# Node-degree table computation folded from its own phase into the setup phase's engine streams

A Trainium2 kernel in raw Bass, reviewed for correctness before it was run.

## The reference

~~~python
import numpy as np
import jax
import jax.numpy as jnp
def _softmax(x, axis=-1):
    return jax.nn.softmax(x, axis=axis)
def _gelu(x):
    return jax.nn.gelu(x, approximate=True)
def _silu(x):
    return jax.nn.silu(x)
def _sigmoid(x):
    return jax.nn.sigmoid(x)
def _layernorm(x, axis=-1, eps=1e-05):
    m = jnp.mean(x, axis=axis, keepdims=True)
    v = jnp.var(x, axis=axis, keepdims=True)
    return (x - m) / jnp.sqrt(v + eps)
def _scatter_add(tgt, idx, src, axis=0):
    return tgt.at[idx].add(src)
def _segment_sum(src, seg, n):
    return jax.ops.segment_sum(src, seg, n)
kernel_name = 'mk_gnn_preln_d4_gnn_r64_d8da99'
def setup_inputs(seed: int=0):
    np.random.seed(seed)
    _w = jnp.asarray
    def _rec_inputs():
        import jax
        import jax.numpy as jnp
        _gk = jax.random.key(seed)
        x = -0.000202 + 1 * jax.random.normal(jax.random.fold_in(_gk, 1), (100000, 128), jnp.float32)
        src = jax.random.randint(jax.random.fold_in(_gk, 2), (25000,), 0, 100000, jnp.int32)
        dst = jnp.minimum((100000 * jax.random.uniform(jax.random.fold_in(_gk, 3), (25000,)) ** 2.0).astype(jnp.int32), 99999)
        _o = jnp.argsort(dst, stable=True)
        src = src[_o]
        dst = dst[_o]
        edge_attr_2 = -0.000414295 + 0.999828 * jax.random.normal(jax.random.fold_in(_gk, 11), (25000, 2), jnp.float32)
        edge_weight = jax.random.uniform(jax.random.fold_in(_gk, 13), (25000,), jnp.float32, 0.0, 0.999999)
        return (x, src, dst, edge_attr_2, edge_weight)
    x, src, dst, edge_attr_2, edge_weight = _rec_inputs()
    def _L0_gnn_setup():
        import jax, jax.numpy as jnp
        import numpy as np
        N_NODES = 50000
        N_EDGES = 25000
        D_FEAT = 128
        key = jax.random.key(seed)
        k1, k2, k3 = jax.random.split(key, 3)
        x = jax.random.normal(k1, (N_NODES, D_FEAT), dtype=jnp.float32)
        edge_index = jax.random.randint(k2, (2, N_EDGES), 0, N_NODES, dtype=jnp.int64)
        edge_attr = jax.random.uniform(k3, (N_EDGES,), dtype=jnp.float32)
        return {'x': x, 'edge_index': edge_index, 'edge_attr': edge_attr}
    _L0_gnn_all = _L0_gnn_setup()
    _L0_gnn_in = {k: v for k, v in _L0_gnn_all.items() if k in ()}
    del _L0_gnn_all
    def _L1_gnn_setup():
        import jax, jax.numpy as jnp
        import numpy as np
        N_NODES = 100000
        N_EDGES = 25000
        D_IN = 128
        D_HID = 128
        def _sage_conv(x, src, dst, W_l, W_r, b, num_nodes):
            msgs = x[src]
            agg = jax.ops.segment_sum(msgs, dst, num_segments=num_nodes)
            deg = jax.ops.segment_sum(jnp.ones((src.shape[0],), x.dtype), dst, num_segments=num_nodes)
            agg = agg / jnp.maximum(deg, 1.0)[:, None]
            return agg @ W_l.T + b + x @ W_r.T
        key = jax.random.key(seed)
        ks = jax.random.split(key, 8)
        s = 1.0 / np.sqrt(D_IN)
        return {'x': jax.random.normal(ks[0], (N_NODES, D_IN), dtype=jnp.float32), 'edge_index': jax.random.randint(ks[1], (2, N_EDGES), 0, N_NODES, dtype=jnp.int64), 'W1_l': jax.random.uniform(ks[2], (D_HID, D_IN), jnp.float32, -s, s), 'W1_r': jax.random.uniform(ks[3], (D_HID, D_IN), jnp.float32, -s, s), 'b1': jnp.zeros((D_HID,), jnp.float32), 'W2_l': jax.random.uniform(ks[4], (D_HID, D_HID), jnp.float32, -s, s), 'W2_r': jax.random.uniform(ks[5], (D_HID, D_HID), jnp.float32, -s, s), 'b2': jnp.zeros((D_HID,), jnp.float32)}
    _L1_gnn_all = _L1_gnn_setup()
    _L1_gnn_in = {k: v for k, v in _L1_gnn_all.items() if k in ('W1_l', 'W1_r', 'b1', 'W2_l', 'W2_r', 'b2')}
    del _L1_gnn_all
    def _L2_gnn_setup():
        import jax, jax.numpy as jnp
        import numpy as np
        N_NODES = 50000
        N_EDGES = 12500
        IN_DIM = 128
        OUT_DIM = 128
        EDGE_DIM = 2
        LN_EPS = 1e-05
        key = jax.random.key(seed)
        ks = jax.random.split(key, 8)
        s = lambda fan_in: 1.0 / np.sqrt(fan_in)
        x = jax.random.normal(ks[0], (N_NODES, IN_DIM), dtype=jnp.float32)
        edge_attr = jax.random.normal(ks[1], (N_EDGES, EDGE_DIM), dtype=jnp.float32)
        mW1 = jax.random.normal(ks[2], (2 * IN_DIM + EDGE_DIM, OUT_DIM), dtype=jnp.float32) * s(2 * IN_DIM + EDGE_DIM)
        mb1 = jnp.zeros((OUT_DIM,), jnp.float32)
        mW2 = jax.random.normal(ks[3], (OUT_DIM, OUT_DIM), dtype=jnp.float32) * s(OUT_DIM)
        mb2 = jnp.zeros((OUT_DIM,), jnp.float32)
        uW1 = jax.random.normal(ks[4], (IN_DIM + OUT_DIM, OUT_DIM), dtype=jnp.float32) * s(IN_DIM + OUT_DIM)
        ub1 = jnp.zeros((OUT_DIM,), jnp.float32)
        uW2 = jax.random.normal(ks[5], (OUT_DIM, OUT_DIM), dtype=jnp.float32) * s(OUT_DIM)
        ub2 = jnp.zeros((OUT_DIM,), jnp.float32)
        gamma = jnp.ones((OUT_DIM,), jnp.float32)
        beta = jnp.zeros((OUT_DIM,), jnp.float32)
        edge_index = jax.random.randint(ks[6], (2, N_EDGES), 0, N_NODES, dtype=jnp.int64 if jax.config.jax_enable_x64 else jnp.int32)
        return {'x': x, 'edge_attr': edge_attr, 'mW1': mW1, 'mb1': mb1, 'mW2': mW2, 'mb2': mb2, 'uW1': uW1, 'ub1': ub1, 'uW2': uW2, 'ub2': ub2, 'gamma': gamma, 'beta': beta, 'edge_index': edge_index}
    _L2_gnn_all = _L2_gnn_setup()
    _L2_gnn_in = {k: v for k, v in _L2_gnn_all.items() if k in ('mW1', 'mb1', 'mW2', 'mb2', 'uW1', 'ub1', 'uW2', 'ub2', 'gamma', 'beta')}
    del _L2_gnn_all
    def _L3_gnn_setup():
        import jax, jax.numpy as jnp
        import numpy as np
        N_NODES = 50000
        N_EDGES = 12500
        D = 128
        key = jax.random.key(seed)
        ks = jax.random.split(key, 6)
        x = jax.random.normal(ks[0], (N_NODES, D), dtype=jnp.float32)
        edge_index = jax.random.randint(ks[1], (2, N_EDGES), 0, N_NODES, dtype=jnp.int64)
        s = 1.0 / np.sqrt(D)
        W_self = jax.random.uniform(ks[2], (D, D), jnp.float32, -s, s)
        b_self = jax.random.uniform(ks[3], (D,), jnp.float32, -s, s)
        W_neighbor = jax.random.uniform(ks[4], (D, D), jnp.float32, -s, s)
        b_neighbor = jax.random.uniform(ks[5], (D,), jnp.float32, -s, s)
        return {'x': x, 'edge_index': edge_index, 'W_self': W_self, 'b_self': b_self, 'W_neighbor': W_neighbor, 'b_neighbor': b_neighbor}
    _L3_gnn_all = _L3_gnn_setup()
    _L3_gnn_in = {k: v for k, v in _L3_gnn_all.items() if k in ('W_self', 'b_self', 'W_neighbor', 'b_neighbor')}
    del _L3_gnn_all
    return {'x': x, 'src': src, 'dst': dst, 'edge_attr_2': edge_attr_2, 'edge_weight': edge_weight, 'L1_gnn_W1_l': _L1_gnn_in['W1_l'], 'L1_gnn_W1_r': _L1_gnn_in['W1_r'], 'L1_gnn_b1': _L1_gnn_in['b1'], 'L1_gnn_W2_l': _L1_gnn_in['W2_l'], 'L1_gnn_W2_r': _L1_gnn_in['W2_r'], 'L1_gnn_b2': _L1_gnn_in['b2'], 'L2_gnn_mW1': _L2_gnn_in['mW1'], 'L2_gnn_mb1': _L2_gnn_in['mb1'], 'L2_gnn_mW2': _L2_gnn_in['mW2'], 'L2_gnn_mb2': _L2_gnn_in['mb2'], 'L2_gnn_uW1': _L2_gnn_in['uW1'], 'L2_gnn_ub1': _L2_gnn_in['ub1'], 'L2_gnn_uW2': _L2_gnn_in['uW2'], 'L2_gnn_ub2': _L2_gnn_in['ub2'], 'L2_gnn_gamma': _L2_gnn_in['gamma'], 'L2_gnn_beta': _L2_gnn_in['beta'], 'L3_gnn_W_self': _L3_gnn_in['W_self'], 'L3_gnn_b_self': _L3_gnn_in['b_self'], 'L3_gnn_W_neighbor': _L3_gnn_in['W_neighbor'], 'L3_gnn_b_neighbor': _L3_gnn_in['b_neighbor']}
def reference(x, src, dst, edge_attr_2, edge_weight, L1_gnn_W1_l, L1_gnn_W1_r, L1_gnn_b1, L1_gnn_W2_l, L1_gnn_W2_r, L1_gnn_b2, L2_gnn_mW1, L2_gnn_mb1, L2_gnn_mW2, L2_gnn_mb2, L2_gnn_uW1, L2_gnn_ub1, L2_gnn_uW2, L2_gnn_ub2, L2_gnn_gamma, L2_gnn_beta, L3_gnn_W_self, L3_gnn_b_self, L3_gnn_W_neighbor, L3_gnn_b_neighbor):
    import jax
    import jax.numpy as jnp
    def _L0_gnn_ref(x, edge_index, edge_attr):
        import jax, jax.numpy as jnp
        import numpy as np
        N_NODES = 50000
        N_EDGES = 25000
        D_FEAT = 128
        row, col = (edge_index[0], edge_index[1])
        num_nodes = x.shape[0]
        deg = jax.ops.segment_sum(jnp.ones_like(edge_attr), row, num_segments=num_nodes)
        deg_inv_sqrt = jnp.where(deg > 0, deg ** (-0.5), 0.0)
        w = deg_inv_sqrt[row] * edge_attr * deg_inv_sqrt[col]
        w = jnp.where(row == col, 0.0, w)
        agg = jax.ops.segment_sum(w[:, None] * x[col], row, num_segments=num_nodes)
        out = agg + (deg_inv_sqrt * deg_inv_sqrt)[:, None] * x
        return out
    def _L1_gnn_ref(x, edge_index, W1_l, W1_r, b1, W2_l, W2_r, b2):
        import jax, jax.numpy as jnp
        import numpy as np
        N_NODES = 100000
        N_EDGES = 25000
        D_IN = 128
        D_HID = 128
        def _sage_conv(x, src, dst, W_l, W_r, b, num_nodes):
            msgs = x[src]
            agg = jax.ops.segment_sum(msgs, dst, num_segments=num_nodes)
            deg = jax.ops.segment_sum(jnp.ones((src.shape[0],), x.dtype), dst, num_segments=num_nodes)
            agg = agg / jnp.maximum(deg, 1.0)[:, None]
            return agg @ W_l.T + b + x @ W_r.T
        src, dst = (edge_index[0], edge_index[1])
        n = x.shape[0]
        h = jax.nn.relu(_sage_conv(x, src, dst, W1_l, W1_r, b1, n))
        h = jax.nn.relu(_sage_conv(h, src, dst, W2_l, W2_r, b2, n))
        return h
    def _L2_gnn_ref(x, edge_attr, mW1, mb1, mW2, mb2, uW1, ub1, uW2, ub2, gamma, beta, edge_index):
        import jax, jax.numpy as jnp
        import numpy as np
        N_NODES = 50000
        N_EDGES = 12500
        IN_DIM = 128
        OUT_DIM = 128
        EDGE_DIM = 2
        LN_EPS = 1e-05
        num_nodes = x.shape[0]
        src, dst = (edge_index[0], edge_index[1])
        msg_in = jnp.concatenate([x[src], x[dst], edge_attr], axis=-1)
        msgs = jnp.maximum(msg_in @ mW1 + mb1, 0.0) @ mW2 + mb2
        agg = jax.ops.segment_sum(msgs, dst, num_segments=num_nodes)
        cnt = jax.ops.segment_sum(jnp.ones((dst.shape[0],), x.dtype), dst, num_segments=num_nodes)
        agg = agg / jnp.clip(cnt, 1.0)[:, None]
        upd_in = jnp.concatenate([x, agg], axis=-1)
        upd = jnp.maximum(upd_in @ uW1 + ub1, 0.0) @ uW2 + ub2
        upd = upd + x
        mu = jnp.mean(upd, axis=-1, keepdims=True)
        var = jnp.mean(jnp.square(upd - mu), axis=-1, keepdims=True)
        return (upd - mu) * jax.lax.rsqrt(var + LN_EPS) * gamma + beta
    def _L3_gnn_ref(x, edge_index, W_self, b_self, W_neighbor, b_neighbor):
        import jax, jax.numpy as jnp
        import numpy as np
        N_NODES = 50000
        N_EDGES = 12500
        D = 128
        num_nodes = x.shape[0]
        src = edge_index[0]
        dst = edge_index[1]
        gathered = x[dst]
        seg_sum = jax.ops.segment_sum(gathered, src, num_segments=num_nodes)
        counts = jax.ops.segment_sum(jnp.ones_like(src, dtype=x.dtype), src, num_segments=num_nodes)
        mean = seg_sum / jnp.maximum(counts, 1.0)[:, None]
        x_self = x @ W_self.T + b_self
        neigh = mean @ W_neighbor.T + b_neighbor
        neigh = jnp.where((counts > 0)[:, None], neigh, 0.0)
        return jax.nn.relu(x_self + neigh)
    edge_index = jnp.stack([src, dst])
    h = jnp.maximum(_layernorm(x, axis=-1), 0.0)
    x = x + _L0_gnn_ref(h, edge_index, edge_weight)
    h = jnp.maximum(_layernorm(x, axis=-1), 0.0)
    x = x + _L1_gnn_ref(h, edge_index, L1_gnn_W1_l, L1_gnn_W1_r, L1_gnn_b1, L1_gnn_W2_l, L1_gnn_W2_r, L1_gnn_b2)
    h = jnp.maximum(_layernorm(x, axis=-1), 0.0)
    x = x + _L2_gnn_ref(h, edge_attr_2, L2_gnn_mW1, L2_gnn_mb1, L2_gnn_mW2, L2_gnn_mb2, L2_gnn_uW1, L2_gnn_ub1, L2_gnn_uW2, L2_gnn_ub2, L2_gnn_gamma, L2_gnn_beta, edge_index)
    h = jnp.maximum(_layernorm(x, axis=-1), 0.0)
    x = x + _L3_gnn_ref(h, edge_index, L3_gnn_W_self, L3_gnn_b_self, L3_gnn_W_neighbor, L3_gnn_b_neighbor)
    return x
_drawn_inputs = setup_inputs
def setup_inputs(seed=0):
    import zlib
    import numpy as np
    out = dict(_drawn_inputs(seed))
    spreads = {'L1_gnn_b1': (0.0, 0.295),
     'L1_gnn_b2': (0.0, 0.1),
     'L2_gnn_mb1': (0.0, 0.8),
     'L2_gnn_mb2': (0.0, 0.552),
     'L2_gnn_ub1': (0.0, 0.1),
     'L2_gnn_ub2': (0.0, 0.1),
     'L2_gnn_gamma': (1.0, 0.2),
     'L2_gnn_beta': (0.0, 0.1)}
    factors = {'edge_attr_2': 7.258, 'L3_gnn_b_self': 3.343, 'L3_gnn_b_neighbor': 6.151}
    for name, (base, spread) in spreads.items():
        noise = np.random.default_rng([zlib.crc32(name.encode()), seed]).standard_normal(out[name].shape)
        drawn = base * np.exp(spread * noise) if base else spread * noise
        out[name] = jnp.asarray(drawn.astype(out[name].dtype))
    for name, factor in factors.items():
        out[name] = (out[name] * factor).astype(out[name].dtype)
    return out
~~~

## The kernel before

This version passed the check below.

Parts that the change does not touch are left out, as marked.

~~~python
import concourse.bass as bass
from concourse import mybir
from concourse.bass import DynSlice
from contextlib import ExitStack
F32, I32 = mybir.dt.float32, mybir.dt.int32
BF16, F16 = mybir.dt.bfloat16, mybir.dt.float16
ALU = mybir.AluOpType
ACT = mybir.ActivationFunctionType
N, E, D = 100000, 25000, 128
P = 128
T = 4
CH = P * T
U = 2
HALF = P * U
G = 5
NCH = -(-E // (G * CH)) * G
RD = NCH // G
EP = NCH * CH
PAD = EP - E
LOW = 400
HIGH = 126
NT = 2 * HIGH * LOW
DUMP = -(-(N + PAD) // P) * P
ZR = -(-(DUMP + CH) // (P * NCH))
R = P * NCH * ZR
S = 2
EPS = 1e-5
EARLIER = 1024.0
W1, W2, WT = 144, 272, 400
WS = 144
KS, KD, EW, DISD, INVD, INVS, SKS, SKD, EA = 0, 4, 8, 12, 16, 20, 24, 28, 32
RF = 40
DENSE = {"gcn": (11,) * 6, "sage1": (10,) * 3, "sage2": (10,) * 5, "mlp": (10,) * 2, "mean": (10,) * 3}
PARTS = [rounds for stage in DENSE.values() for rounds in stage]
# ... lines 35 to 39 left out
VECTOR, SCALAR, TENSOR, GPSIMD, SYNC = "vector", "scalar", "tensor", "gpsimd", "sync"
TIMES = {
# ... lines 42 to 240 left out
HANDOFF = {VECTOR: 120, SCALAR: 130, TENSOR: 200, GPSIMD: 2300, SYNC: 2300}
LANDED = 2800
AHEAD = ("fetch", "get_keys", "get_xs", "get_h", "get_x", "get_g", "get_side")
PATIENCE = 100
# ... lines 245 to 346 left out
LN = (("stats", VECTOR, 790), ("mean_var", VECTOR, 310), ("std", SCALAR, 205), ("rstd", VECTOR, 95),
# ... lines 348 to 358 left out
def norm_vector(nc, dve, done, at, i, pre, name, b, x):
# ... lines 360 to 365 left out
    if name == pre + "rstd":
        dve.wait_ge(done, at.before(i, name))
        nc.vector.reciprocal(b.rs[:, :], b.sd[:, :]).then_inc(done, 1)
    if name == pre + "shift":
        dve.wait_ge(done, at.before(i, name))
        nc.vector.scalar_tensor_tensor(out=b.sh[:, :], in0=b.mv[:, :, 0], scalar=-1.0, in1=b.rs[:, :],
                                       op0=ALU.mult, op1=ALU.mult).then_inc(done, 1)
def norm_scalar(nc, act, done, at, i, pre, name, b, eps, out, x, func):
    if name == pre + "std":
        act.wait_ge(done, at.before(i, name))
        nc.scalar.activation(b.sd[:, :], b.mv[:, :, 1], ACT.Sqrt, bias=eps).then_inc(done, 1)
    if name == pre + "norm":
        act.wait_ge(done, at.before(i, name))
# ... lines 379 to 416 left out
class Tables:
    def __init__(self, nc):
        def dram(name, shape, dt):
            return nc.dram_tensor(name, shape, dt, kind="Internal").ap()
# ... lines 421 to 442 left out
class Consts:
    def __init__(self, sb):
# ... lines 445 to 456 left out
        self.mask = sb("mask", [P, U, HALF], BF16)
        self.gidx = sb("gidx", [P, NCH, 2 * T], I32)
        self.rec = sb("rec", [P, NCH, RF], F32)
        self.leads = sb("leads", [P, NCH, T], I32)
        self.leadd = sb("leadd", [P, NCH, T], I32)
def fill_rows(eng, table, a, b, row, filled, c, z=0, rows=ZR):
    to = table[:, a:b].rearrange("(c p z) f -> c p z f", p=P, z=ZR)[c][:, z:z + rows, :]
# ... lines 464 to 469 left out
def setup_phase(nc, k, tb, inp, hist):
    with ExitStack() as ctx:
        def sb(name, shape, dt):
            return ctx.enter_context(nc.sbuf_tensor(name, shape, dt))
        def sem(name):
            return ctx.enter_context(nc.semaphore(name))
        NE = NCH * T
# ... lines 477 to 481 left out
        bsplit = sb("bsplit", [5, 3, D], BF16)
        keyI = sb("keyI", [P, 2, NCH, T], I32)
        gidx, rec = k.gidx, k.rec
        ewt = sb("ewt", [P, NCH, T], F32)
        keyF = sb("keyF", [P, 2, NE], F32)
        quoI = sb("quoI", [P, 2, NE], I32)
        quo = sb("quo", [P, 2, NE], F32)
        rest = sb("rest", [P, 2, NE], F32)
        under = sb("under", [P, 2, NE], F32)
        fix = sb("fix", [P, 2, NE], F32)
        neq = sb("neq", [P, NCH, T], F32)
        spare = sb("spare", [P, NCH, T], F32)
        parts = sb("parts", [P, NCH, 4 * T], F32)
        iota = sb("iota", [P, LOW], F16)
        zh = sb("zh", [P, LOW], F16)
        hi = [sb(f"hi{c}", [P, 2 * T, 2 * HIGH], F16) for c in range(S)]
        lo = [sb(f"lo{c}", [P, 2 * T, LOW], F16) for c in range(S)]
        xs = [sb(f"xs{c}", [P, T, D], F32) for c in range(G)]
        tps = ctx.enter_context(nc.psum_tensor("tps", [P, 2, 512], F32))
        kps = ctx.enter_context(nc.psum_tensor("kps", [P, 4, P], F32))
        krows = sb("krows", [P, 4, P], F32)
        zero_set, const_set, memzero = sem("zero_set"), sem("const_set"), sem("memzero")
        padded, index_in, edges_in, weights_in = sem("padded"), sem("index_in"), sem("edges_in"), sem("weights_in")
        bias_in, split_out, split_in, rows_in = sem("bias_in"), sem("split_out"), sem("split_in"), sem("rows_in")
        filled, linked = sem("filled"), sem("linked")
        turned, rows_set, rows_out = sem("turned"), sem("rows_set"), sem("rows_out")
        pads_out, ew_in = sem("pads_out"), sem("ew_in")
        transposed, weights_ready, rec_zero, rec_in = sem("transposed"), sem("weights_ready"), sem("rec_zero"), sem("rec_in")
        led = [sem(f"led{c}") for c in range(S)]
        counted = [sem(f"counted{c}") for c in range(S)]
        gathered = [sem(f"gathered{c}") for c in range(G)]
        kept = [sem(f"kept{c}") for c in range(G)]
        block = ctx.enter_context(nc.Block())
        LINKS = 11
        RECS = 6
        @block.gpsimd
        def _(pool):
            nc.gpsimd.memset(zero[:, :], 0.0).then_inc(zero_set, 1)
            nc.gpsimd.iota(padkey[:, :], pattern=[[1, PAD]], base=N, channel_multiplier=0).then_inc(zero_set, 1)
            nc.gpsimd.memset(rec[:, :, :], 0.0).then_inc(rec_zero, 1)
# ... lines 522 to 529 left out
            nc.gpsimd.memset(zh[:, :], 0.0)
            nc.gpsimd.iota(iota[:, :], pattern=[[1, LOW]], base=0, channel_multiplier=0,
                           allow_small_or_imprecise_dtypes=True)
            nc.gpsimd.iota(spare[:, :, :], pattern=[[0, NCH], [1, T]], base=DUMP, channel_multiplier=T,
                           allow_small_or_imprecise_dtypes=True)
            pool.wait_ge(memzero, 2)
            nc.gpsimd.affine_select(out=k.ident[:, :], in_=k.ident[:, :], compare_op=ALU.not_equal, fill=1.0,
                                    base=0, pattern=[[-1, P]], channel_multiplier=1)
            for u in range(U):
                last = nc.gpsimd.affine_select(out=k.mask[:, u, :], in_=k.mask[:, u, :], compare_op=ALU.is_gt,
                                               fill=1.0, base=u * P, pattern=[[-1, HALF]], channel_multiplier=1)
            last.then_inc(const_set, 1)
# ... lines 542 to 570 left out
        def _(act):
# ... lines 572 to 593 left out
                act.dma_start(brows[n:n + 1, 0, :], inp[name].unsqueeze(0)).then_inc(bias_in, 16)
            act.dma_start(brows[3:4, 1, :], inp["L3_gnn_b_neighbor"].unsqueeze(0)).then_inc(bias_in, 16)
            m = inp["L2_gnn_mW1"]
            u = inp["L2_gnn_uW1"]
            for n, w in enumerate((m[0:D, :], m[D:2 * D, :], inp["L2_gnn_mW2"], u[0:D, :], u[D:2 * D, :],
                                   inp["L2_gnn_uW2"])):
                act.dma_start(k.wD[:, n, :], w).then_inc(weights_in, 16)
            for n, name in enumerate(("L2_gnn_mb1", "L2_gnn_ub1", "L1_gnn_b1")):
                act.dma_start(k.bcol[:, n:n + 1], inp[name].unsqueeze(1)).then_inc(weights_in, 16)
            act.dma_start(k.gamma[:, :], inp["L2_gnn_gamma"].partition_broadcast(P)).then_inc(weights_in, 16)
            act.dma_start(k.beta[:, :], inp["L2_gnn_beta"].partition_broadcast(P)).then_inc(weights_in, 16)
            for n, name in enumerate(("L1_gnn_b1", "L1_gnn_b2")):
                act.dma_start(k.b12[:, n * D:(n + 1) * D], inp[name].partition_broadcast(P)).then_inc(rows_in, 16)
            for t in range(T):
                act.dma_start(k.wC[2 * t:2 * t + 2, t, :], m[2 * D:2 * D + 2, :]).then_inc(weights_in, 16)
            act.wait_ge(zero_set, 3)
            for c in range(NCH):
                fill_rows(act, tb.node, 0, W1, k.zero[:, 0:W1], filled, c)
            act.wait_ge(split_out, 1)
            act.dma_start(tb.split, bsplit[:, :, :]).then_inc(split_in, 16)
            act.wait_ge(split_in, 16)
            act.dma_start(k.brow[0:3, :, :], tb.split.rearrange("b s f -> s b f")).then_inc(split_in, 16)
            act.wait_ge(split_in, 32)
            act.wait_ge(rows_in, 32)
            act.wait_ge(weights_in, 16 * (6 + 6 + 3 + 2 + T))
            act.wait_ge(filled, NCH * 16)
        @block.vector
        def _(dve):
            links = [0]
            def link(ins):
                links[0] += 1
                ins.then_inc(linked, 1)
                dve.wait_ge(linked, links[0])
            dve.wait_ge(edges_in, 32)
            link(nc.vector.tensor_copy(keyF[:, :, :], keyI[:, :, :, :].rearrange("p n c t -> p n (c t)")))
            link(nc.vector.tensor_scalar(quoI[:, :, :], keyF[:, :, :], 1.0 / LOW, None, ALU.mult))
            link(nc.vector.tensor_copy(quo[:, :, :], quoI[:, :, :]))
            link(nc.vector.scalar_tensor_tensor(out=rest[:, :, :], in0=quo[:, :, :], scalar=-float(LOW), in1=keyF[:, :, :],
                                                op0=ALU.mult, op1=ALU.add))
            link(nc.vector.tensor_scalar(under[:, :, :], rest[:, :, :], 0.0, None, ALU.is_lt))
            link(nc.vector.tensor_scalar(fix[:, :, :], rest[:, :, :], float(LOW), None, ALU.is_ge))
            link(nc.vector.tensor_tensor(fix[:, :, :], fix[:, :, :], under[:, :, :], ALU.subtract))
            for n in range(2):
                for a, ins in ((2 * n * T, lambda o, n=n: nc.vector.tensor_tensor(
                                   o, quo[:, n, :].rearrange("p (c t) -> p c t", t=T),
                                   fix[:, n, :].rearrange("p (c t) -> p c t", t=T), ALU.add)),
                               ((2 * n + 1) * T, lambda o, n=n: nc.vector.scalar_tensor_tensor(
                                   out=o, in0=fix[:, n, :].rearrange("p (c t) -> p c t", t=T), scalar=-float(LOW),
                                   in1=rest[:, n, :].rearrange("p (c t) -> p c t", t=T), op0=ALU.mult, op1=ALU.add))):
                    link(ins(parts[:, :, a:a + T]))
            dve.wait_ge(const_set, 1)
            assert links[0] == LINKS
            for i in range(NCH // S):
                for c in range(S):
                    if i > 0:
                        dve.wait_ge(counted[c], i)
                    for n in range(2):
                        for t in range(T):
                            part = parts[:, i * S + c, 2 * n * T + t:2 * n * T + t + T + 1]
                            nc.vector.tensor_scalar(hi[c][:, n * T + t, :], iota[:, 0:2 * HIGH], part[:, 0:1], None, ALU.is_equal)
                            last = nc.vector.tensor_scalar(lo[c][:, n * T + t, :], iota[:, :], part[:, T:T + 1], None, ALU.is_equal)
                    last.then_inc(led[c], 1)
            dve.wait_ge(turned, 1)
            nc.vector.tensor_copy(krows[:, 0:2, :], kps[:, 0:2, :])
            nc.vector.tensor_copy(krows[0:NE - P, 2:4, :], kps[0:NE - P, 2:4, :]).then_inc(rows_set, 1)
            dve.wait_ge(rec_zero, 1)
            dve.wait_ge(ew_in, 16)
            keys = [keyF[:, n, :].rearrange("p (c t) -> p c t", t=T) for n in range(2)]
            link(nc.vector.tensor_tensor(neq[:, :, :], keys[0], keys[1], ALU.not_equal))
            link(nc.vector.tensor_tensor(rec[:, :, EW:EW + T], ewt[:, :, :], neq[:, :, :], ALU.mult))
            for n, (key, skip) in enumerate(((KS, SKS), (KD, SKD))):
                link(nc.vector.tensor_copy(rec[:, :, key:key + T], keys[n]))
                link(nc.vector.tensor_tensor(rec[:, :, skip:skip + T], spare[:, :, :], keys[n], ALU.subtract))
            assert links[0] == LINKS + RECS
            dve.wait_ge(bias_in, 16 * 6)
            link(nc.vector.tensor_tensor(bres[:, 0, :], brows[:, 0, :], brows[:, 1, :], ALU.add))
            link(nc.vector.tensor_copy(bsplit[:, 0, :], bres[:, 0, :]))
            link(nc.vector.tensor_tensor(bres[:, 1, :], bres[:, 0, :], bsplit[:, 0, :], ALU.subtract))
            link(nc.vector.tensor_copy(bsplit[:, 1, :], bres[:, 1, :]))
            link(nc.vector.tensor_tensor(bres[:, 2, :], bres[:, 1, :], bsplit[:, 1, :], ALU.subtract))
            nc.vector.tensor_copy(bsplit[:, 2, :], bres[:, 2, :]).then_inc(split_out, 1)
            dve.wait_ge(transposed, 1)
            nc.vector.tensor_copy(k.wT[:, 0:4, :], tiled(tps[:, 0, :]))
            nc.vector.tensor_copy(k.wT[:, 4:6, :], tiled(tps[:, 1, 0:2 * D])).then_inc(weights_ready, 1)
        @block.tensor
        def _(pe):
            pe.wait_ge(const_set, 1)
            pe.wait_ge(linked, 1)
            for n in range(2):
                nc.tensor.transpose(kps[:, n, :], keyF[:, n, 0:P], k.ident[:, :])
                last = nc.tensor.transpose(kps[0:NE - P, 2 + n, :], keyF[:, n, P:NE], k.ident[:, :])
            last.then_inc(turned, 1)
            for n in range(2):
                for b in range(2):
                    nc.tensor.matmul(hist[0:HIGH, n, b, 0:LOW], zh[:, 0:HIGH], zh[:, :], start=True, stop=False,
                                     skip_group_check=True)
            for i in range(NCH // S):
                for c in range(S):
                    pe.wait_ge(led[c], i + 1)
                    for n in range(2):
                        for t in range(T):
                            for b in range(2):
                                last = nc.tensor.matmul(hist[0:HIGH, n, b, 0:LOW], hi[c][:, n * T + t, b * HIGH:(b + 1) * HIGH],
                                                        lo[c][:, n * T + t, :], start=False, stop=False, skip_group_check=True)
                    last.then_inc(counted[c], 1)
            pe.wait_ge(weights_in, 16 * (6 + 6 + 3 + 2 + T))
            for n in range(6):
                last = nc.tensor.transpose(tps[:, n // 4, n % 4 * D:(n % 4 + 1) * D], wraw[:, n, :], k.ident[:, :])
            last.then_inc(transposed, 1)
def small_table_phase(nc, tb, hist):
    with ExitStack() as ctx:
        def sb(name, shape, dt):
            return ctx.enter_context(nc.sbuf_tensor(name, shape, dt))
        val = sb("val", [P, 2, LOW, 2], F32)
        some = sb("some", [P, 2, 2, LOW], F32)
        root = sb("root", [P, 2, LOW], F32)
        rroot = sb("rroot", [P, 2, LOW], F32)
        ind = sb("ind", [P, 2, LOW], F32)
        step = ctx.enter_context(nc.semaphore("table_step"))
        stored = ctx.enter_context(nc.semaphore("table_stored"))
        block = ctx.enter_context(nc.Block())
        q = slice(0, HIGH)
        @block.vector
        def _(dve):
            nc.vector.tensor_scalar(some[q, 0, :, :], hist[q, 0, :, 0:LOW], 1.0, None, ALU.max).then_inc(step, 1)
            nc.vector.tensor_scalar(ind[q, :, :], hist[q, 0, :, 0:LOW], 0.0, None, ALU.is_gt)
            nc.vector.tensor_scalar(some[q, 1, :, :], hist[q, 1, :, 0:LOW], 1.0, None, ALU.max).then_inc(step, 1)
            dve.wait_ge(step, 3)
            nc.vector.reciprocal(val[q, :, :, 1], some[q, 1, :, :])
            nc.vector.reciprocal(rroot[q, :, :], root[q, :, :]).then_inc(step, 1)
            dve.wait_ge(step, 4)
            nc.vector.tensor_tensor(val[q, :, :, 0], rroot[q, :, :], ind[q, :, :], ALU.mult).then_inc(step, 1)
        @block.scalar
        def _(act):
            act.wait_ge(step, 2)
            nc.scalar.activation(root[q, :, :], some[q, 0, :, :], ACT.Sqrt).then_inc(step, 1)
            act.wait_ge(step, 5)
            act.dma_start(tb.small.rearrange("(b h l) k -> h b (l k)", h=HIGH, l=LOW),
                          val[q, :, :, :].rearrange("h b l k -> h b (l k)")).then_inc(stored, 16)
            act.wait_ge(stored, 16)
def phase_tools(ctx, nc, phase):
    sems = []
    def finish():
        nc.clear_and_free_semaphores(sems)
        nc.all_engine_barrier()
    ctx.callback(finish)
    def sb(name, shape, dt):
        return ctx.enter_context(nc.sbuf_tensor(f"{phase}_{name}", shape, dt))
    def sem(name):
        sems.append(nc.alloc_semaphore(f"{phase}_{name}"))
        return sems[-1]
    def banks(n):
        return [ctx.enter_context(nc.psum_tensor(f"{phase}_p{c}", [P, 512], F32)) for c in range(n)]
    return sb, sem, banks
def dense_nodes(bank, res):
    return ([Node("x_in", SYNC, 450, after=(("x2", 1, 0),), main=False)]
            + ln("h1_", after=(("x_in", 0, 0),))
            + [Node("turn", TENSOR, 480, take=bank), Node("hT", SCALAR, 500), Node("mix", TENSOR, 960),
# ... lines 752 to 761 left out
class Dense:
    def __init__(self, sb, sem, k, phase, banks, shared, res):
# ... lines 764 to 776 left out
        self.x_in = [sem(f"dx_in{d}") for d in n]
        self.stored = [sem(f"dstored{d}") for d in n]
    def rows(self, i, d):
        return DynSlice(i * CH + first_row(self.phase, d), CH)
# ... lines 781 to 789 left out
def dense_sync(sp, dn, inp, out, name, i, d):
# ... lines 791 to 797 left out
    if name == "store":
        sp.wait_ge(dn.done[d], dn.at.after(i, "out"))
        sp.dma_start(out[dn.rows(i, d), :].rearrange("(p t) f -> p t f", t=T), dn.y[d][:, :, :]).then_inc(dn.stored[d], 16)
    if name == "end":
        sp.wait_ge(dn.stored[d], dn.many[d] * 16 + 1)
def dense_vector(nc, dve, k, dn, name, i, d):
    done, at, p, x, x2, h, y = dn.done[d], dn.at, dn.p[d], dn.x[d], dn.x2[d], dn.h[d], dn.y[d]
# ... lines 805 to 808 left out
    if name == "res":
        dve.wait_ge(dn.stored[d], i * 16 + 1)
        dve.wait_ge(done, at.before(i, name))
        nc.vector.tensor_tensor(flat(y[:, :, :]), p[:, :], flat(h[:, :, :]), ALU.add).then_inc(done, 1)
    norm_vector(nc, dve, done, at, i, "t_", name, dn.b[d], y if dn.res == VECTOR else tiled(p))
    norm_vector(nc, dve, done, at, i, "h3_", name, dn.b[d], y)
    if name == "x2":
        dve.wait_ge(done, at.before(i, name))
        nc.vector.scalar_tensor_tensor(out=flat(x2[:, :, :]), in0=p[:, :], scalar=0.0, in1=flat(x[:, :, :]),
                                       op0=ALU.max, op1=ALU.add).then_inc(done, 1)
    if name == "gamma":
        dve.wait_ge(done, at.before(i, name))
        nc.vector.tensor_tensor(y[:, :, :], y[:, :, :], k.gamma[:, :].unsqueeze(1).to_broadcast([P, T, D]), ALU.mult).then_inc(done, 1)
    if name == "beta":
        dve.wait_ge(done, at.before(i, name))
# ... lines 824 to 827 left out
    if name == "out":
        dve.wait_ge(done, at.before(i, name))
        nc.vector.scalar_tensor_tensor(out=flat(y[:, :, :]), in0=p[:, :], scalar=0.0, in1=flat(y[:, :, :]),
                                       op0=ALU.max, op1=ALU.add).then_inc(done, 1)
def dense_scalar(nc, act, k, dn, name, i, d):
    done, at, p, hT, h, y = dn.done[d], dn.at, dn.p[d], dn.hT[d], dn.h[d], dn.y[d]
# ... lines 834 to 836 left out
    if name == "t_norm" and dn.res == TENSOR:
        act.wait_ge(dn.stored[d], i * 16 + 1)
    norm_scalar(nc, act, done, at, i, "t_", name, dn.b[d], eps, y, y if dn.res == VECTOR else tiled(p), ACT.Identity)
    norm_scalar(nc, act, done, at, i, "h3_", name, dn.b[d], eps, h, y, ACT.Relu)
# ... lines 841 to 871 left out
FETCH = 2600
ADD = 3800
class EdgeSide:
    def __init__(self, sb, sem, k, nodes, banks, width=D):
        L = range(G)
# ... lines 877 to 908 left out
def match_keys(nc, dve, k, e, i, c, key, weight):
# ... lines 910 to 912 left out
    tiles(lambda t: nc.vector.tensor_scalar(e.same[c][:, t, :], key_half(e, c, t), field(k, i, c, key)[:, t:t + 1],
                                            weight[:, t:t + 1], ALU.is_equal, ALU.mult)).then_inc(e.done[c], 1)
def leaders_vector(nc, dve, k, e, name, i, c, key, skip, counts, dup, leads):
    if name == "lead":
# ... lines 917 to 922 left out
    if name == "dup":
        dve.wait_ge(e.done[c], e.at.before(i, name))
        nc.vector.scalar_tensor_tensor(out=dup[:, :], in0=counts[:, 0:T], scalar=EARLIER, in1=field(k, i, c, skip),
                                       op0=ALU.is_ge, op1=ALU.mult).then_inc(e.done[c], 1)
    if name == "leader":
        dve.wait_ge(e.done[c], e.at.before(i, name))
# ... lines 929 to 953 left out
def gcn_phase(nc, k, tb, inp, out):
    with ExitStack() as ctx:
        sb, sem, banks = phase_tools(ctx, nc, "gcn")
        L = range(G)
        FILL = ("weigh", "x_mean_var", "x_norm", "y", "lead", "match", "combine", "keep")
# ... lines 959 to 985 left out
        def _(sp):
# ... lines 987 to 1000 left out
            for c in L:
                sp.wait_ge(e.kept[c], RD * 16 + 1)
            sp.wait_ge(e.filled, NCH * len(FILL) * 16)
            for d in range(len(dn.many)):
                dense_sync(sp, dn, inp, out, "end", dn.many[d], d)
# ... lines 1006 to 1032 left out
        def _(dve):
            def step(name, i, s):
# ... lines 1035 to 1045 left out
                if name == "y":
                    dve.wait_ge(e.kept[c], i * 16 + 1)
                    dve.wait_ge(e.done[c], at.before(i, name))
                    tiles(lambda t: nc.vector.scalar_tensor_tensor(out=y[c][:, t, :], in0=h[c][:, t, :], scalar=dis2[c][:, t:t + 1],
                                                                   in1=x[c][:, t, :], op0=ALU.mult, op1=ALU.add)).then_inc(e.done[c], 1)
                leaders_vector(nc, dve, k, e, name, i, c, KS, SKS, e.comb[c][:, :, D], dup[c], k.leads)
                if name == "match":
# ... lines 1053 to 1083 left out
def sage1_phase(nc, k, tb, inp, out):
    with ExitStack() as ctx:
        sb, sem, banks = phase_tools(ctx, nc, "sage1")
        L = range(G)
        FILL = ("x1", "combine")
# ... lines 1089 to 1113 left out
        def _(sp):
# ... lines 1115 to 1136 left out
            for c in L:
                sp.wait_ge(e.kept[c], RD * 32 + 1)
            sp.wait_ge(e.filled, NCH * len(FILL) * 16)
            for d in range(len(dn.many)):
                dense_sync(sp, dn, inp, out, "end", dn.many[d], d)
# ... lines 1142 to 1162 left out
        def _(dve):
            def step(name, i, s):
# ... lines 1165 to 1170 left out
                if name == "counts":
                    dve.wait_ge(e.gathered[c], (i + 1) * T * 16)
                    dve.wait_ge(e.done[c], at.before(i, name))
                    nc.vector.reciprocal(field(k, i, c, INVS), agg[c][:, :, D]).then_inc(e.done[c], 1)
                if name == "self":
                    dve.wait_ge(e.done[c], at.before(i, name))
                    tiles(lambda t: nc.vector.scalar_tensor_tensor(out=x1[c][:, t, :], in0=h[c][:, t, :], scalar=field(k, i, c, INVS)[:, t:t + 1],
                                                                   in1=xs[c][:, t, :], op0=ALU.mult, op1=ALU.add)).then_inc(e.done[c], 1)
                if name == "x1":
                    dve.wait_ge(e.done[c], at.before(i, name))
                    tiles(lambda t: nc.vector.scalar_tensor_tensor(out=x1[c][:, t, :], in0=agg[c][:, t, 0:D], scalar=dis[c][:, t:t + 1],
                                                                   in1=x1[c][:, t, :], op0=ALU.mult, op1=ALU.add)).then_inc(e.done[c], 1)
                norm_vector(nc, dve, e.done[c], at, i, "h_", name, e.b[c], x1[c])
                leaders_vector(nc, dve, k, e, name, i, c, KD, SKD, count[c], dup[c], k.leadd)
# ... lines 1185 to 1189 left out
        def _(act):
            def step(name, i, s):
# ... lines 1192 to 1197 left out
                if name == "root":
                    act.wait_ge(e.done[c], at.before(i, name))
                    nc.scalar.activation(dis[c][:, :], field(k, i, c, INVS), ACT.Sqrt).then_inc(e.done[c], 1)
                norm_scalar(nc, act, e.done[c], at, i, "h_", name, e.b[c], k.eps[:, :], h[c], x1[c], ACT.Relu)
                if name == "sumT":
# ... lines 1203 to 1225 left out
def sage2_phase(nc, k, tb, inp, out):
    with ExitStack() as ctx:
        sb, sem, banks = phase_tools(ctx, nc, "sage2")
        L = range(G)
        FILL = ("mix", "combine")
# ... lines 1231 to 1248 left out
        def _(sp):
# ... lines 1250 to 1270 left out
            for c in L:
                sp.wait_ge(e.kept[c], RD * 16 + 1)
            sp.wait_ge(e.filled, NCH * len(FILL) * 16)
            for d in range(len(dn.many)):
                dense_sync(sp, dn, inp, out, "end", dn.many[d], d)
# ... lines 1276 to 1350 left out
def mlp_phase(nc, k, tb, inp, out):
    with ExitStack() as ctx:
        sb, sem, banks = phase_tools(ctx, nc, "mlp")
        L = range(G)
        FILL = ("x2s", "x1d", "x2d", "msg")
# ... lines 1356 to 1380 left out
        plan = make_plan(e.nodes + dn.nodes, "mlp")
        def each(name, shape):
            return [sb(f"{name}{c}", shape, F32) for c in L]
        a2, gs, xs, yd, v = (each(n, [P, T, D]) for n in ("a2", "gs", "xs", "yd", "v"))
# ... lines 1385 to 1394 left out
        def _(sp):
# ... lines 1396 to 1438 left out
            for c in L:
                for kept in (kept_x2s, kept_x2d, kept_h2d):
                    sp.wait_ge(kept[c], RD * 16)
            sp.wait_ge(e.filled, NCH * len(FILL) * 16)
            for d in range(len(dn.many)):
                dense_sync(sp, dn, inp, out, "end", dn.many[d], d)
# ... lines 1445 to 1468 left out
        def _(dve):
            def step(name, i, s):
# ... lines 1471 to 1478 left out
                if name == "x2s":
                    dve.wait_ge(x_in[c], (i + 1) * 16)
                    dve.wait_ge(done, at.before(i, name))
                    nc.vector.scalar_tensor_tensor(out=flat(xs[c][:, :, :]), in0=flat(a2[c][:, :, :]), scalar=0.0, in1=flat(xs[c][:, :, :]),
                                                   op0=ALU.max, op1=ALU.add).then_inc(done, 1)
                norm_vector(nc, dve, done, at, i, "s_", name, e.b[c], xs[c])
                if name == "x1d":
# ... lines 1486 to 1488 left out
                    tiles(lambda t: nc.vector.scalar_tensor_tensor(out=yd[c][:, t, :], in0=w[c][:, t, 0:D],
                                                                   scalar=field(k, i, c, DISD)[:, t:t + 1], in1=yd[c][:, t, :],
                                                                   op0=ALU.mult, op1=ALU.add)).then_inc(done, 1)
                norm_vector(nc, dve, done, at, i, "d_", name, e.b[c], yd[c])
                if name == "plus_d":
                    dve.wait_ge(done, at.before(i, name))
                    nc.vector.tensor_tensor(v[c][:, :, :], tiled(e.p[c][:, :]), w[c][:, :, W2:WT], ALU.add).then_inc(done, 1)
                if name == "x2d":
                    dve.wait_ge(done, at.before(i, name))
                    nc.vector.scalar_tensor_tensor(out=flat(yd[c][:, :, :]), in0=flat(v[c][:, :, :]), scalar=0.0, in1=flat(yd[c][:, :, :]),
                                                   op0=ALU.max, op1=ALU.add).then_inc(done, 1)
                norm_vector(nc, dve, done, at, i, "e_", name, e.b[c], yd[c])
                if name == "eaT":
# ... lines 1502 to 1586 left out
def update_vector(nc, dve, k, e, name, i, c, x2, h2, y):
# ... lines 1588 to 1593 left out
    if name == "gamma":
        dve.wait_ge(done, at.before(i, name))
        nc.vector.tensor_tensor(y[:, :, :], y[:, :, :], k.gamma[:, :].unsqueeze(1).to_broadcast([P, T, D]), ALU.mult).then_inc(done, 1)
    if name == "beta":
        dve.wait_ge(done, at.before(i, name))
# ... lines 1599 to 1627 left out
def mean_phase(nc, k, tb, inp, out):
    with ExitStack() as ctx:
        sb, sem, banks = phase_tools(ctx, nc, "mean")
        L = range(G)
# ... lines 1632 to 1641 left out
        plan = make_plan(e.nodes + dn.nodes, "mean")
        def each(name, shape):
            return [sb(f"{name}{c}", shape, F32) for c in L]
        s3, x2, h2, y, h3 = (each(n, [P, T, D]) for n in ("s3", "x2", "h2", "y", "h3"))
# ... lines 1646 to 1697 left out
        def _(dve):
            def step(name, i, s):
# ... lines 1700 to 1705 left out
                if name == "out":
                    dve.wait_ge(e.done[c], at.before(i, name))
                    nc.vector.scalar_tensor_tensor(out=flat(y[c][:, :, :]), in0=e.p[c][:, :], scalar=0.0, in1=flat(y[c][:, :, :]),
                                                   op0=ALU.max, op1=ALU.add).then_inc(e.done[c], 1)
                if name == "match":
                    match_keys(nc, dve, k, e, i, c, KS, field(k, i, c, INVS))
# ... lines 1712 to 1749 left out
class FinalSide:
    def __init__(self, sb, sem, nodes, banks):
        L = range(G)
# ... lines 1753 to 1757 left out
def final_phase(nc, k, tb, out):
    with ExitStack() as ctx:
        sb, sem, banks = phase_tools(ctx, nc, "final")
        L = range(G)
# ... lines 1762 to 1774 left out
        plan = make_plan(e.nodes, "final")
        def each(name, shape):
            return [sb(f"{name}{c}", shape, F32) for c in L]
        x2, h2, y, h3, od = (each(n, [P, T, D]) for n in ("x2", "h2", "y", "h3", "od"))
# ... lines 1779 to 1849 left out
        def _(dve):
            def step(name, i, c):
                if name == "uniq":
                    dve.wait_ge(keys_in[c], (i + 1) * 32)
                    dve.wait_ge(e.done[c], at.before(i, name))
                    for n, key in enumerate((KD, KS)):
                        for u in range(U):
                            nc.vector.scalar_tensor_tensor(
                                out=junk[c][:, n * U + u, :], in0=krow[c][:, n, :], scalar=field(k, i, c, key)[:, U + u:U + u + 1],
                                in1=ones[:, :], op0=ALU.is_equal, op1=ALU.mult,
                                accum_out=seen[c][:, n, u:u + 1])
                    nc.vector.tensor_scalar(skip[c][:, :], field(k, i, c, DISD), 0.0, float(N), ALU.is_gt, ALU.mult).then_inc(e.done[c], 1)
                if name == "drop":
                    dve.wait_ge(e.done[c], at.before(i, name))
                    nc.vector.scalar_tensor_tensor(out=skip[c][:, U:T], in0=seen[c][:, 0, :], scalar=float(N), in1=skip[c][:, U:T],
                                                   op0=ALU.mult, op1=ALU.add).then_inc(e.done[c], 1)
                if name == "rows":
                    wait_rounds(dve, written["write_d"][c], i, T * 16)
# ... lines 1868 to 1871 left out
                    nc.vector.scalar_tensor_tensor(out=rows_s[c][:, U:T], in0=seen[c][:, 1, :], scalar=float(N), in1=leads[:, U:T],
                                                   op0=ALU.mult, op1=ALU.add)
                    nc.vector.tensor_tensor(rows_d[c][:, :], skip[c][:, :], leadd, ALU.add).then_inc(e.done[c], 1)
                if name == "s_stats":
# ... lines 1876 to 1880 left out
                if name == "out":
                    dve.wait_ge(e.done[c], at.before(i, name))
                    nc.vector.scalar_tensor_tensor(out=flat(y[c][:, :, :]), in0=e.p[c][:, :], scalar=0.0, in1=flat(y[c][:, :, :]),
                                                   op0=ALU.max, op1=ALU.add).then_inc(e.done[c], 1)
            start(dve, *e.done)
            dve.wait_ge(ones_set, 1)
# ... lines 1887 to 1892 left out
            rounds(step, plan)
        @block.tensor
        def _(pe):
            def step(name, i, c):
                s = s34[c][i % 2]
                update_tensor(nc, pe, k, e, name, i, c, h2[c], lambda t: s[:, t, 0:D], h3[c], hT[c], uT[c],
                              (e.gathered[c][i % 2], (i // 2 + 1) * T * 16))
                if name == "mix3":
                    pe.wait_ge(e.done[c], at.before(i, name))
                    rows_matmul(nc, e.p[c], hT[c], k.wT[:, 4, :], (k.ident[:, :], lambda t: s[:, t, D:2 * D]),
                                (k.ones[:, :], k.brow[:, 3, :])).then_inc(e.done[c], 1)
            rounds(step, plan)
def gnn_program(nc, inp, out):
    tb = Tables(nc)
    with ExitStack() as ctx:
        k = Consts(lambda name, shape, dt: ctx.enter_context(nc.sbuf_tensor(name, shape, dt)))
        with nc.psum_tensor("hist", [P, 2, 2, 512], F32) as hist:
            setup_phase(nc, k, tb, inp, hist)
            small_table_phase(nc, tb, hist)
        gcn_phase(nc, k, tb, inp, out)
        sage1_phase(nc, k, tb, inp, out)
        sage2_phase(nc, k, tb, inp, out)
        mlp_phase(nc, k, tb, inp, out)
        mean_phase(nc, k, tb, inp, out)
        final_phase(nc, k, tb, out)
_INS = ["x", "src", "dst", "edge_attr_2", "edge_weight", "L1_gnn_W1_l", "L1_gnn_W1_r", "L1_gnn_b1", "L1_gnn_W2_l",
        "L1_gnn_W2_r", "L1_gnn_b2", "L2_gnn_mW1", "L2_gnn_mb1", "L2_gnn_mW2", "L2_gnn_mb2", "L2_gnn_uW1", "L2_gnn_ub1",
        "L2_gnn_uW2", "L2_gnn_ub2", "L2_gnn_gamma", "L2_gnn_beta", "L3_gnn_W_self", "L3_gnn_b_self",
        "L3_gnn_W_neighbor", "L3_gnn_b_neighbor"]
def kernel(**inputs):
    import numpy as _np
    import concourse.bacc as _bacc
    from concourse import mybir as _mybir
    from concourse.bass_utils import run_bass_kernel_spmd as _run
    nc = _bacc.Bacc("TRN2", target_bir_lowering=False, num_devices=1)
    arrays, inp = {}, {}
    for name in _INS:
        a = _np.ascontiguousarray(inputs[name])
        arrays["in_" + name] = a
        inp[name] = nc.dram_tensor("in_" + name, a.shape, _mybir.dt.from_np(a.dtype), kind="ExternalInput").ap()
    out = nc.dram_tensor("out_0", (N, D), F32, kind="ExternalOutput").ap()
# ... lines 1934 to 1937 left out
~~~

## The change

The small per-node table (inverse square root of one degree, reciprocal of the other) used to be built in its own phase, after setup had finished and all engines had met. This version moves that work into the setup block so it overlaps with record building, bias splitting and weight transposes. The vector engine reads the histogram as soon as both matmul streams report their last chunk. The scalar engine takes the square root between its existing DMAs, and the finished table is stored before the block closes.

~~~diff
--- before.py
+++ after.py
@@ -499,8 +499,15 @@
         xs = [sb(f"xs{c}", [P, T, D], F32) for c in range(G)]
         tps = ctx.enter_context(nc.psum_tensor("tps", [P, 2, 512], F32))
         kps = ctx.enter_context(nc.psum_tensor("kps", [P, 4, P], F32))
         krows = sb("krows", [P, 4, P], F32)
+        val = sb("val", [P, 2, LOW, 2], F32)
+        some = sb("some", [P, 2, 2, LOW], F32)
+        root = sb("root", [P, 2, LOW], F32)
+        rroot = sb("rroot", [P, 2, LOW], F32)
+        ind = sb("ind", [P, 2, LOW], F32)
+        table_step, table_out = sem("table_step"), sem("table_out")
+        q = slice(0, HIGH)
         zero_set, const_set, memzero = sem("zero_set"), sem("const_set"), sem("memzero")
         padded, index_in, edges_in, weights_in = sem("padded"), sem("index_in"), sem("edges_in"), sem("weights_in")
         bias_in, split_out, split_in, rows_in = sem("bias_in"), sem("split_out"), sem("split_in"), sem("rows_in")
         filled, linked = sem("filled"), sem("linked")
@@ -608,15 +615,21 @@
                 act.dma_start(k.wC[2 * t:2 * t + 2, t, :], m[2 * D:2 * D + 2, :]).then_inc(weights_in, 16)
             act.wait_ge(zero_set, 3)
             for c in range(NCH):
                 fill_rows(act, tb.node, 0, W1, k.zero[:, 0:W1], filled, c)
+            act.wait_ge(table_step, 2)
+            nc.scalar.activation(root[q, :, :], some[q, 0, :, :], ACT.Sqrt).then_inc(table_step, 1)
             act.wait_ge(split_out, 1)
             act.dma_start(tb.split, bsplit[:, :, :]).then_inc(split_in, 16)
             act.wait_ge(split_in, 16)
             act.dma_start(k.brow[0:3, :, :], tb.split.rearrange("b s f -> s b f")).then_inc(split_in, 16)
             act.wait_ge(split_in, 32)
             act.wait_ge(rows_in, 32)
             act.wait_ge(weights_in, 16 * (6 + 6 + 3 + 2 + T))
+            act.wait_ge(table_step, 5)
+            act.dma_start(tb.small.rearrange("(b h l) k -> h b (l k)", h=HIGH, l=LOW),
+                          val[q, :, :, :].rearrange("h b l k -> h b (l k)")).then_inc(table_out, 16)
+            act.wait_ge(table_out, 16)
             act.wait_ge(filled, NCH * 16)
         @block.vector
         def _(dve):
             links = [0]
@@ -652,8 +665,13 @@
                             part = parts[:, i * S + c, 2 * n * T + t:2 * n * T + t + T + 1]
                             nc.vector.tensor_scalar(hi[c][:, n * T + t, :], iota[:, 0:2 * HIGH], part[:, 0:1], None, ALU.is_equal)
                             last = nc.vector.tensor_scalar(lo[c][:, n * T + t, :], iota[:, :], part[:, T:T + 1], None, ALU.is_equal)
                     last.then_inc(led[c], 1)
+            for c in range(S):
+                dve.wait_ge(counted[c], NCH // S)
+            nc.vector.tensor_scalar(some[q, 0, :, :], hist[q, 0, :, 0:LOW], 1.0, None, ALU.max).then_inc(table_step, 1)
+            nc.vector.tensor_scalar(ind[q, :, :], hist[q, 0, :, 0:LOW], 0.0, None, ALU.is_gt)
+            nc.vector.tensor_scalar(some[q, 1, :, :], hist[q, 1, :, 0:LOW], 1.0, None, ALU.max).then_inc(table_step, 1)
             dve.wait_ge(turned, 1)
             nc.vector.tensor_copy(krows[:, 0:2, :], kps[:, 0:2, :])
             nc.vector.tensor_copy(krows[0:NE - P, 2:4, :], kps[0:NE - P, 2:4, :]).then_inc(rows_set, 1)
             dve.wait_ge(rec_zero, 1)
@@ -674,8 +692,13 @@
             nc.vector.tensor_copy(bsplit[:, 2, :], bres[:, 2, :]).then_inc(split_out, 1)
             dve.wait_ge(transposed, 1)
             nc.vector.tensor_copy(k.wT[:, 0:4, :], tiled(tps[:, 0, :]))
             nc.vector.tensor_copy(k.wT[:, 4:6, :], tiled(tps[:, 1, 0:2 * D])).then_inc(weights_ready, 1)
+            dve.wait_ge(table_step, 3)
+            nc.vector.reciprocal(val[q, :, :, 1], some[q, 1, :, :])
+            nc.vector.reciprocal(rroot[q, :, :], root[q, :, :]).then_inc(table_step, 1)
+            dve.wait_ge(table_step, 4)
+            nc.vector.tensor_tensor(val[q, :, :, 0], rroot[q, :, :], ind[q, :, :], ALU.mult).then_inc(table_step, 1)
         @block.tensor
         def _(pe):
             pe.wait_ge(const_set, 1)
             pe.wait_ge(linked, 1)
@@ -699,39 +722,8 @@
             pe.wait_ge(weights_in, 16 * (6 + 6 + 3 + 2 + T))
             for n in range(6):
                 last = nc.tensor.transpose(tps[:, n // 4, n % 4 * D:(n % 4 + 1) * D], wraw[:, n, :], k.ident[:, :])
             last.then_inc(transposed, 1)
-def small_table_phase(nc, tb, hist):
-    with ExitStack() as ctx:
-        def sb(name, shape, dt):
-            return ctx.enter_context(nc.sbuf_tensor(name, shape, dt))
-        val = sb("val", [P, 2, LOW, 2], F32)
-        some = sb("some", [P, 2, 2, LOW], F32)
-        root = sb("root", [P, 2, LOW], F32)
-        rroot = sb("rroot", [P, 2, LOW], F32)
-        ind = sb("ind", [P, 2, LOW], F32)
-        step = ctx.enter_context(nc.semaphore("table_step"))
-        stored = ctx.enter_context(nc.semaphore("table_stored"))
-        block = ctx.enter_context(nc.Block())
-        q = slice(0, HIGH)
-        @block.vector
-        def _(dve):
-            nc.vector.tensor_scalar(some[q, 0, :, :], hist[q, 0, :, 0:LOW], 1.0, None, ALU.max).then_inc(step, 1)
-            nc.vector.tensor_scalar(ind[q, :, :], hist[q, 0, :, 0:LOW], 0.0, None, ALU.is_gt)
-            nc.vector.tensor_scalar(some[q, 1, :, :], hist[q, 1, :, 0:LOW], 1.0, None, ALU.max).then_inc(step, 1)
-            dve.wait_ge(step, 3)
-            nc.vector.reciprocal(val[q, :, :, 1], some[q, 1, :, :])
-            nc.vector.reciprocal(rroot[q, :, :], root[q, :, :]).then_inc(step, 1)
-            dve.wait_ge(step, 4)
-            nc.vector.tensor_tensor(val[q, :, :, 0], rroot[q, :, :], ind[q, :, :], ALU.mult).then_inc(step, 1)
-        @block.scalar
-        def _(act):
-            act.wait_ge(step, 2)
-            nc.scalar.activation(root[q, :, :], some[q, 0, :, :], ACT.Sqrt).then_inc(step, 1)
-            act.wait_ge(step, 5)
-            act.dma_start(tb.small.rearrange("(b h l) k -> h b (l k)", h=HIGH, l=LOW),
-                          val[q, :, :, :].rearrange("h b l k -> h b (l k)")).then_inc(stored, 16)
-            act.wait_ge(stored, 16)
 def phase_tools(ctx, nc, phase):
     sems = []
     def finish():
         nc.clear_and_free_semaphores(sems)
@@ -1907,9 +1899,8 @@
     with ExitStack() as ctx:
         k = Consts(lambda name, shape, dt: ctx.enter_context(nc.sbuf_tensor(name, shape, dt)))
         with nc.psum_tensor("hist", [P, 2, 2, 512], F32) as hist:
             setup_phase(nc, k, tb, inp, hist)
-            small_table_phase(nc, tb, hist)
         gcn_phase(nc, k, tb, inp, out)
         sage1_phase(nc, k, tb, inp, out)
         sage2_phase(nc, k, tb, inp, out)
         mlp_phase(nc, k, tb, inp, out)
~~~

## The check

The check is the build for the chip, then a run in the instruction-level simulator with its race detector on. The run must end, and the outputs must be finite and agree with the reference within bounds. The ways it can end:

A. it passes
B. a data race: two accesses to the same memory (SBUF, PSUM or DRAM) that nothing orders, a PSUM bank conflict among them
C. a semaphore race: a wait that different increments can meet, or an increment or clear that is not ordered with a wait and can change what the wait sees
D. deadlock or hang: instructions wait on each other for ever, whether the build finds the cycle, the simulator stops, or the run times out
E. NaN or inf turns up in an output or on the way
F. wrong values: finite, but they differ from the reference by more than the check allows
G. a read of memory that was never written or still holds another tile's data, or an access out of bounds
H. the build refuses the kernel: no space, an operand or instruction that the hardware rules do not allow, or a check of the builder such as low-precision accumulation
I. the chip stops the program with an error

## The review, before the run

**Histogram read (PSUM).** This is the riskiest place, because the phase boundary used to order it.
- PE writes `hist` and DVE now reads it in the same block. `NCH` is 50 and `S` is 2, so PE runs 25 trips and raises each `counted[c]` to exactly 25.
- DVE waits for `NCH // S` = 25 on both semaphores. The increment sits on the last matmul of each chunk, and PE completes matmuls in program order, so all four histogram regions are final.
- The clearing matmuls with `start=True` come earlier on PE.
- Reading a group that never set `stop` is what the old phase did too.

**Bank conflicts.** `hist` takes 4 banks, `tps` 2 and `kps` 1, so 7 of 8, each tensor a whole number of banks. After the last count PE writes only `tps`, so DVE's histogram reads share no bank with it.

**`table_step` sequence.**
- DVE raises it to 1 and 2. ACT waits for 2 and raises it to 3.
- DVE waits for 3, raises it to 4, waits for 4 and raises it to 5. ACT waits for 5.
- Each increment after the second follows a wait on the previous value, so no wait can be met by a different increment.

**Same-engine dependences on DVE.**
- `ind` is written before the second increment. It is read only after the waits for 3 and 4.
- `some[q, 1]` is complete at value 2, which value 3 implies.
- `rroot` is guarded by the wait for 4.
- `val[..., 1]` is written ahead of the `rroot` instruction that raises 4, so the table DMA after the wait for 5 sees both columns.

**Deadlock.**
- ACT's new `wait_ge(table_step, 2)` stands before `wait_ge(split_out, 1)`. DVE posts the two table increments before it posts `split_out`, so ACT's later work already depended on the same DVE progress.
- The weight, bias and fill DMAs shown are issued before the new wait. PE's `weights_in` wait and DVE's `bias_in` wait are therefore not held back.
- DVE's tail waits for `transposed`, then for 3. ACT supplies 3 with no dependence on that tail.
- ACT's wait for 5 follows `split_out`, `split_in`, `rows_in` and `weights_in`, none of which needs the DVE tail.

**The other counters.** No new instruction goes through `link`, so the assertions on `LINKS` and `LINKS + RECS` still hold.

**Table store.** `table_out` reaches 16 and ACT waits for it before the block ends. `val` cannot be released while the DMA reads it, and the GCN phase starts after the store has landed. The rearranged destination covers 2·126·400 = 100800 rows, as before. Nothing shown in setup reads `tb.small`, and the old order would have made such a read premature.

**Space.** The additions per partition are `val` 6400, `some` 6400, and `root`, `rroot`, `ind` 3200 each, 22400 bytes in all. The visible setup tensors come to roughly 60 KB, and the constants appear to be a few tens of KB. The Trainium skill's SBUF page gives about 208 KiB usable, so there is ample room. Two more semaphores on about 36 stay below the 256 on the core, of which some are reserved.

**Names and closures.** `q`, `val`, `some`, `root`, `ind` are not reassigned in the visible engine functions. The tensor names do not collide with visible ones.

**Sqrt on ACT.** It carries no explicit bias tensor, exactly as before. It runs after DVE's wait on `const_set`, so early Pool initialisation precedes it.

**Numerics and uninitialised reads.** The operations and the partition slice 0..125 are unchanged. Inputs to the root and reciprocals are at least 1, and `ind` zeroes the empty nodes. Only written partitions are read.

**Removed phase boundary.** Setup still ends with its block exit and semaphore release, the same form that separated setup from the small phase and that phase from GCN.

The place that deserves the least trust is DVE's early read of `hist`. The two waits for 25 close it. What remains is hidden setup code and the semaphore handover straight into the GCN phase.

Chances: A 93%, B 2%, C 1%, D 1%, E 0.3%, F 0.7%, G 0.5%, H 1.3%, I 0.2%.

Forecast: A.

## The result

The version passed the check. It also gave the right result on a Trainium2 chip.

## Which parts matter

Each of these was run through the same check:

- the change without its part at lines 619 to 619 (from `act.wait_ge(filled, NCH * 16)`) of the kernel before: produced NaN or inf ("NonfiniteError: small has 256 nan elements, 100% of the runs that the gather moves")
- the change without its part at lines 678 to 678 (from `@block.tensor`) of the kernel before: deadlocked ("DeadlockException: Deadlock detected! / simulate(): machine quiescent with 5 timeline(s) still parked — deadlock: /   core 0 I-2745: parked on SemWait { wait: SyncWait { sync_type: semaphore, id: 97, ant_name: Some("barrier_Pool_Activation_PE_DVE_SP_release"), wait_mode: sem_ge_imm, wait_value: Some(1), wait_reg: None }, receive_overhead_ns: 12 }")
- the change without its part at lines 703 to 1911 (from `def small_table_phase(nc, tb, hist):`) of the kernel before: was refused by the build ("ValueError: Tensor name 'val' already used (TensorDebugInfo(tensor_name='val', format='NHCW', shape=VecI64([128, 2, 400, 2]))) /   line 1957, in kernel: gnn_program(nc, inp, out) /   line 1934, in gnn_program: small_table_phase(nc, tb, hist)")

## Why

The move is safe because each ordering the removed phase boundary supplied is now supplied by a semaphore wait inside setup, and the block end still separates setup from the GCN phase.

**Reading `hist`.** PE accumulates the four histogram regions, and DVE now reads them in the same block.
- `NCH` is 50 and `S` is 2, so PE makes 25 trips. Each raises `counted[c]` by one, on the last matmul of a chunk.
- DVE first executes `dve.wait_ge(counted[c], NCH // S)` for both slots, which is 25 each. PE writes nothing to `hist` after that.
- The waits inside DVE's own loop reach only `i` = 24. They prove that the chunks of the second-to-last trip are done, not the last ones. Without the two new waits, DVE could read counts that PE was still adding to (not run).

**Banks.** `hist` fills 4 banks, `tps` 2 and `kps` 1. After its last count PE writes only `tps`, so the histogram reads share no bank with it.

**The chain on `table_step`.** DVE raises it to 1 and 2, ACT to 3, DVE to 4 and 5.
- ACT waits for 2 before the Sqrt, and DVE waits for 3 before the reciprocals.
- DVE waits for 4 before multiplying `rroot`, and ACT waits for 5 before the store.
- The wait for 4 matters although writer and reader are the same engine. The Trainium skill's VectorE page reports stale reads between consecutive Vector instructions with no semaphore. Dropping that wait is not run.

**DVE's tail supplies values 4 and 5.** In code order, ACT's `act.wait_ge(table_step, 5)` comes first, in the scalar stream, and DVE's last `.then_inc(table_step, 1)` comes later, in the vector stream. ACT waits for DVE.
- With the tail removed, the run deadlocked with five timelines parked. The one printed is parked on `barrier_Pool_Activation_PE_DVE_SP_release`.
- That fits one engine never reaching the closing barrier. That the missing engine is ACT follows from the code, since its own line is not printed.

**No cycle in the full version.** ACT's Sqrt comes before `act.wait_ge(split_out, 1)`. DVE posts values 1 and 2 before it posts `split_out`, and waits for 3 only after posting it. If ACT's Sqrt had stood after the `split_out` wait, and DVE's wait for 3 before the `split_out` increment, ACT would have waited for DVE and DVE for ACT (not run).

**The store.** ACT writes `tb.small` and waits for `table_out` to reach 16 before the block ends. The table has therefore landed, and `val` is free, before later phases start. With this part removed, the run reported "small has 256 nan elements, 100% of the runs that the gather moves". So a gather reads this table, and nothing else had filled the bytes it moved.

**Removing the old phase.** With the old function and its call kept, the build refused the kernel with "Tensor name 'val' already used". Setup's own `ExitStack` has closed by the time the old phase runs, so closing the scope did not free the name. With these tensor names kept, the old call had to go.

**What is not settled.** No run dropped the `counted` waits, the Sqrt part or the wait on `table_out` alone. Those arguments rest on the code and the pass. Setup lines that are left out, such as the one that raises `ew_in`, are covered only by the pass and the chip result.

## On a chip

The result states that this version also gave the right result on a Trainium2 chip, so correctness there is not left to the simulator alone. How many runs that covers, and whether the overlap saves time, rest on nothing shown.

## The review in hindsight

The forecast of A was right. The deciding step was the count on `hist`: "PE runs 25 trips and raises each `counted[c]` to exactly 25", matched to DVE's wait for 25 on both slots. The second was tracing `table_step` from 1 to 5 and finding every increment after the second behind a wait on the previous value.

The deadlock section held up as well. It put ACT's new wait for 2 ahead of `split_out`, and noted that DVE posts both table increments before `split_out`.

One point went less deep. The review says "The tensor names do not collide with visible ones". That is true of the finished version, but it does not mention that this depends on deleting `small_table_phase`. The run that kept the old phase was refused over `val`, although the two sets of tensors never live at the same time.

The review also did not say why the two new `counted` waits are needed beyond the loop's own, which stop at 24. That does not affect the forecast.

## What to carry to other kernels

When a phase is folded into an earlier block, list each ordering that the old boundary gave and find the wait that replaces it: the final count of the producer, every link between engines, and the completion of the last store. A wait inside a double-buffered loop may stop one trip short, so count its largest value before relying on it for the final result. Leaving out the stores or the producers breaks the chain: here a missing store left NaN in the table, and a missing producer deadlocked the block. Tensor names can clash even when the scopes do not overlap, so remove the old copy or rename its tensors.
